# A change to a kernel

A Trainium2 kernel in raw Bass. Each change is traced through the code before it is run; then its result is given, and at the end why.

## The inputs

From the reference program:

~~~python
kernel_name = 'mk_prb_d1_jaxref_r8_ab6775'
_drawn_inputs = setup_inputs
def setup_inputs(seed: int=0):
    np.random.seed(seed)
    _w = jnp.asarray
    def _L0_attn_setup():
        import jax, jax.numpy as jnp
        import numpy as np
        NUM_HEADS = 16
        PAD_ID = 0.0
        key = jax.random.key(seed)
        ks = jax.random.split(key, 9)
        B, T, C = (2, 256, 128)
        x = jax.random.normal(ks[0], (B, T, C), dtype=jnp.float32)
        lim = (6.0 / (C + C)) ** 0.5
        def w(k):
            return jax.random.uniform(k, (C, C), dtype=jnp.float32, minval=-lim, maxval=lim)
        def b(k):
            return jax.random.uniform(k, (C,), dtype=jnp.float32)
        return {'x': x, 'wq_w': w(ks[1]), 'wq_b': b(ks[2]), 'wk_w': w(ks[3]), 'wk_b': b(ks[4]), 'wv_w': w(ks[5]), 'wv_b': b(ks[6]), 'wo_w': w(ks[7]), 'wo_b': b(ks[8])}
    _L0_attn_in = _L0_attn_setup()
    def _L0_ffn_setup():
        import jax, jax.numpy as jnp
        import numpy as np
        N_EXP = 8
        TOP_K = 2
        CAPACITY_FACTOR = 1.25
        key = jax.random.key(seed)
        ks = jax.random.split(key, 5)
        B, T, D = (4, 128, 128)
        H = 4 * D
        E = N_EXP
        x = jax.random.normal(ks[0], (B, T, D), jnp.float32)
        gate_w = jax.random.normal(ks[1], (D, E), jnp.float32) * 0.02
        c_fc = jax.random.normal(ks[2], (E, D, H), jnp.float32) * 0.02
        fc_bias = jnp.zeros((E, 1, H), jnp.float32)
        c_proj = jax.random.normal(ks[3], (E, H, D), jnp.float32) * 0.02
        proj_bias = jnp.zeros((E, 1, D), jnp.float32)
        return dict(x=x, gate_w=gate_w, c_fc=c_fc, fc_bias=fc_bias, c_proj=c_proj, proj_bias=proj_bias)
    _L0_ffn_in = _L0_ffn_setup()
    _d = {'L0_attn_x': _L0_attn_in['x'], 'L0_attn_wq_w': _L0_attn_in['wq_w'], 'L0_attn_wq_b': _L0_attn_in['wq_b'], 'L0_attn_wk_w': _L0_attn_in['wk_w'], 'L0_attn_wk_b': _L0_attn_in['wk_b'], 'L0_attn_wv_w': _L0_attn_in['wv_w'], 'L0_attn_wv_b': _L0_attn_in['wv_b'], 'L0_attn_wo_w': _L0_attn_in['wo_w'], 'L0_attn_wo_b': _L0_attn_in['wo_b'], 'L0_ffn_gate_w': _L0_ffn_in['gate_w'], 'L0_ffn_c_fc': _L0_ffn_in['c_fc'], 'L0_ffn_fc_bias': _L0_ffn_in['fc_bias'], 'L0_ffn_c_proj': _L0_ffn_in['c_proj'], 'L0_ffn_proj_bias': _L0_ffn_in['proj_bias']}
    _x0 = _d['L0_attn_x']
    _d['L0_attn_x'] = jax.random.normal(jax.random.fold_in(jax.random.key(seed), 1), (8, 512, 128), dtype=_x0.dtype)
    del _x0
    return _d
def setup_inputs(seed=0):
    import zlib
    import numpy as np
    out = dict(_drawn_inputs(seed))
    spreads = {'L0_ffn_fc_bias': (0.0, 0.625), 'L0_ffn_proj_bias': (0.0, 0.1)}
    factors = {'L0_attn_wk_b': 8.0}
    for name, (base, spread) in spreads.items():
        noise = np.random.default_rng([zlib.crc32(name.encode()), seed]).standard_normal(out[name].shape)
        drawn = base * np.exp(spread * noise) if base else spread * noise
        out[name] = jnp.asarray(drawn.astype(out[name].dtype))
    for name, factor in factors.items():
        out[name] = (out[name] * factor).astype(out[name].dtype)
    return out
~~~

## The kernel

This version passes the check below. Parts that the changes do not touch are left out, as marked.

~~~python
from contextlib import ExitStack
import concourse.bass as bass
from concourse import mybir
from concourse.alu_op_type import AluOpType as ALU
F32 = mybir.dt.float32
F32R = mybir.dt.float32r
I32 = mybir.dt.int32
ACT = mybir.ActivationFunctionType
AX = mybir.AxisListType
P = 128
B, T, C = 8, 512, 128
H, DH = 16, 8
E, TOPK = 8, 2
HID = 4 * C
N = B * T
CAP = int(1.25 * N * TOPK / E)
SLOTS = E * CAP
NT = N // P
TT = T // P
# ... lines 20 to 23 left out
MASKED = -float(2 ** 100)
UH = 8
UNITS = H // UH
GROUPS = 2 * TT
GB = UNITS * GROUPS
HALVES = 2 * UNITS
ROWS = 4 * DH
TAIL = 2 * ROWS
MASKROW = TAIL + 4
BIGSLOT = 4.0 * SLOTS
CH = [(0, 512), (512, 512), (1024, 256)]
NCH = len(CH)
KN = TOPK * NT
# ... lines 37 to 43 stand in the diff
D_EXPERTS_FROM = D_FIRST + EXPERTS_FROM * D_TURN + D_TURN
class Count:
    def __init__(self, base=0):
        self.base, self.local, self.turn, self.per = base, 0, None, 0
    def enter(self, turn, per):
        self.base, self.local = self.base + self.local, 0
        self.turn, self.per = turn, per
    def leave(self, turns):
        assert self.local == self.per, (self.local, self.per)
        self.base, self.local, self.turn = self.base + turns * self.per, 0, None
# ... lines 54 to 57 left out
    def value(self, k=0):
        if self.turn is None:
            return self.least(k)
        return self.turn * self.per + self.least(k)
def build(nc, x, wq, wk, wv, gate, wo, bq, bk, bv, bo, c_fc, fcb, c_proj, pjb, ident_d, prefix_d, keys_d, tail_d, out):
    with ExitStack() as ctx:
        def sb(name, shape, dt=F32):
            return ctx.enter_context(nc.sbuf_tensor(name, shape, dt))
        def ps(name):
            return ctx.enter_context(nc.psum_tensor(name, [P, 512], F32))
        def sem(name):
            return ctx.enter_context(nc.semaphore(name))
        q_stack = nc.dram_tensor("q_stack", [B, H * ROWS, T], F32, kind="Internal").ap()
        k_stack = nc.dram_tensor("k_stack", [B, H * ROWS, T], F32, kind="Internal").ap()
        mask_row = nc.dram_tensor("mask_row", [B, T], F32, kind="Internal").ap()
        slot_x = nc.dram_tensor("slot_x", [SLOTS, C], F32, kind="Internal").ap()
        slot_y = nc.dram_tensor("slot_y", [SLOTS, C], F32, kind="Internal").ap()
        ident = sb("ident", [P, P])
# ... lines 76 to 82 stand in the diff
        bv_s, bo_s = sb("bv_s", [P, C]), sb("bo_s", [P, C])
        acc = sb("acc", [P, NT, C])
        xn_all = sb("xn_all", [P, NT, C])
# ... lines 86 to 91 stand in the diff
        nmax = [sb(f"nmax{q}", [P, TT, 4]) for q in range(2)]
        nmhl = [sb(f"nmhl{q}", [P, TT, 4, 2], F32R) for q in range(2)]
        nmT = [sb(f"nmT{q}", [8, T], F32R) for q in range(2)]
        pv_s = sb("pv_s", [P, T])
        rsum = sb("rsum", [P, TT, 4, 2])
        attn = sb("attn", [P, TT, C])
        attnT = sb("attnT", [C, T])
        hid = sb("hid", [P, HC, CAP])
        xe = sb("xe", [P, ST, C])
        xeT = sb("xeT", [C, CAP])
# ... lines 102 to 106 left out
        hid_f = hid[:, :, :].rearrange("p a b -> p (a b)")
        parts = {(w, q): hid_f[:, (2 * w + q) * 2 * T:(2 * w + q + 1) * 2 * T].rearrange("p (s t) -> p s t", s=2)
                 for w in range(2) for q in range(2)}
        xst = [xe[:, TT * q:TT * (q + 1), :] for q in range(2)]
        xT = [xeT[:, T * q:T * (q + 1)] for q in range(2)]
        stats = [sb(f"stats{q}", [P, TT, 6]) for q in range(2)]
        mv = [sb(f"mv{q}", [P, TT, 2]) for q in range(2)]
        var = [sb(f"var{q}", [P, TT]) for q in range(2)]
        std = [sb(f"std{q}", [P, TT]) for q in range(2)]
        rstd = [sb(f"rstd{q}", [P, TT]) for q in range(2)]
        mrow = [sb(f"mrow{q}", [1, T], F32R) for q in range(2)]
        logit = sb("logit", [P, NT, E])
        r_eq = sb("r_eq", [P, NT, E])
        r_key = sb("r_key", [P, NT, E])
        top = sb("top", [P, TOPK, NT])
        kmax = sb("kmax", [P, NT])
# ... lines 123 to 130 stand in the diff
        wgt = sb("wgt", [P, KN])
        slot_f = sb("slot_f", [P, KN])
        put_f = sb("put_f", [P, KN])
        put_i = sb("put_i", [P, KN], I32)
        get_i = sb("get_i", [P, KN], I32)
        bA = [ps(f"bA{n}") for n in range(4)]
        bD = [ps(f"bD{n}") for n in range(2)]
        bPV = ps("bPV")
        bX = ps("bX")
        s_const = sem("s_const")
        s_fill = sem("s_fill")
        s_rows = sem("s_rows")
        s_xin = [sem("s_xin0"), sem("s_xin1")]
# ... lines 144 to 151 stand in the diff
        s_lo = sem("s_lo")
        s_vg = sem("s_vg")
        s_ve = sem("s_ve")
        s_mask = sem("s_mask")
        s_wr = [sem("s_wr0"), sem("s_wr1")]
        s_hot = sem("s_hot")
# ... lines 158 to 164 stand in the diff
        s_st = sem("s_st")
        s_exp = sem("s_exp")
        s_pv = sem("s_pv")
        s_pvo = sem("s_pvo")
        s_d = sem("s_d")
        s_dd = sem("s_dd")
# ... lines 171 to 173 left out
        s_nq = [sem("s_nq0"), sem("s_nq1")]
        s_vaug = sem("s_vaug")
        s_w = [sem("s_w0"), sem("s_w1")]
        s_xe = sem("s_xe")
        s_up = sem("s_up")
# ... lines 179 to 185 stand in the diff
        out_v = out.rearrange("(n p) c -> p n c", p=P)
        slot_x_v = slot_x.rearrange("(e s p) c -> e p s c", s=ST, p=P)
        slot_y_v = slot_y.rearrange("(e s p) c -> e p s c", s=ST, p=P)
        def rows(t, b, k=0, n=TT):
            return t[:, bass.ds(b * TT + k, n), :]
        def wait(eng, s, value):
            if not isinstance(value, int) or value > 0:
                eng.wait_ge(s, value)
        def each_batch(eng, step):
            for q in range(2):
                step(q, q)
            with eng.Fori(1, B // 2) as i:
                for q in range(2):
                    step(i * 2 + q, q)
        def each_turn(eng, counts, turn):
            for start, end, experts in ((0, EXPERTS_FROM, False), (EXPERTS_FROM, EXPERTS_TO, True)):
                with eng.Fori(start, end) as b:
                    for c, per, more in counts:
                        c.enter(b - start if start else b, per + more * experts)
                    turn(b, experts, False)
                for c, _, _ in counts:
# ... lines 207 to 224 stand in the diff
                pk = parts[1, q]
                dq = q_stack[b].rearrange("(c r s) t -> c r (s t)", r=2, s=2)
                dk = k_stack[b].rearrange("(c s) t -> c s t", s=4)
                sp.dma_start(dq, pq[:, None, :].to_broadcast([P, 2, 2 * T])).then_inc(s_wr[q], 16)
                for s in range(2):
# ... lines 230 to 244 stand in the diff
                ks = k_stack[b].rearrange("(pair e r) t -> e r pair t", e=2, r=ROWS)
                kd = K[u][:, 4 * q:4 * q + 4, :].bitcast(F32).rearrange("p (pair e) t -> p e pair t", e=2)
                sp.dma_start(Q[u][0:2 * ROWS, 2 * q:2 * q + 2, :].bitcast(F32), qs[:, pair0:pair0 + 2, :]).then_inc(s_load[u][q], 16)
                for e in range(2):
                    sp.dma_start(kd[e * ROWS:(e + 1) * ROWS, e, :, :], ks[e, :, pair0:pair0 + 2, :]
                                 ).then_inc(s_load[u][q], 16)
                sp.dma_start(K[u][MASKROW:MASKROW + 1, 4 * q:4 * q + 4, :].bitcast(F32),
                             mask_row[bass.ds(b, 1), None, :].to_broadcast([1, 4, T])).then_inc(s_load[u][q], 16)
                sp.dma_start(Q[u][TAIL:TAIL + 4, 2 * q:2 * q + 2, :].bitcast(F32), zeros4[:].bitcast(F32)).then_inc(s_load[u][q], 16)
            def max_rows(u, q, m):
                sp.wait_ge(s_ne, m + 1)
# ... lines 256 to 267 stand in the diff
                sp.dma_start(xe[:], slot_x_v[e]).then_inc(s_xe, 16)
            def load_experts(b):
                e = b * 2 - 2 * EXPERTS_FROM
                sp.wait_ge(s_put, KN * 16)
                load_rows(e)
                for q in range(2):
                    sp.dma_start(wfc[q][:], c_fc[e + q]).then_inc(s_w[q], 16)
                    sp.dma_start(wpj[q][:], c_pj_v[e + q]).then_inc(s_w[q], 16)
                    sp.dma_start(fcb_s[q][:], fcb[e + q]).then_inc(s_w[q], 16)
                    sp.dma_start(pjb_s[q][:], pjb[e + q].to_broadcast([P, C])).then_inc(s_w[q], 16)
            def experts(b):
                for q in range(2):
                    e = b * 2 - 2 * EXPERTS_FROM + q
                    before = (b - EXPERTS_FROM) * (D_TURN + D_EXPERTS) + D_EXPERTS_FROM + q * 2 * NCH
                    if q == 0:
                        sp.wait_ge(s_dd, before + NCH)
                        load_rows(e + 1)
                    sp.wait_ge(s_dd, before + 2 * NCH)
                    sp.dma_start(slot_y_v[e], ye[:]).then_inc(s_slot, 16)
            c_pj_v = c_proj.rearrange("e (h p) c -> e p h c", p=P)
            def turn(b, with_experts, last):
# ... lines 289 to 296 left out
                sp.wait_ge(s_st, through + 4 * 4)
                load_quad(b + 1, 0, 0)
                sp.wait_ge(s_st, through + 4 * 8)
                load_quad(b + 1, 0, 1)
                max_rows(1, 1, m + 1)
                sp.wait_ge(s_st, through + 4 * 12)
                load_quad(b + 1, 1, 0)
                max_rows(0, 0, m + 2)
                sp.wait_ge(s_st, through + 4 * 16)
                load_quad(b + 1, 1, 1)
                max_rows(0, 1, m + 3)
                if with_experts:
                    experts(b)
            each_turn(sp, [], turn)
            for b in range(B):
                sp.wait_ge(s_comb, b + 1)
                sp.dma_start(rows(out_v, b), rows(acc, b)).then_inc(s_out, 16)
# ... lines 314 to 340 stand in the diff
                    pool.indirect_dma_start(slot_x, bass.IndirectOffsetOnAxis(ap=put_i[:, col:col + 1], axis=0),
                                            xn_all[:, n, :], None, bounds_check=SLOTS - 1, oob_is_err=False
# ... lines 343 to 358 stand in the diff
                wait(act, s_wr[q], (b - q) * (WR_DMAS * 16 // 2))
                for w, bias in ((0, bq_s), (1, bk_s)):
# ... lines 361 to 381 stand in the diff
                nc.scalar.copy(nmT[q][:], bX[0:8, :]).then_inc(s_ne, 1)
            def group(b, g):
                n = b * GB + g
                for h in range(4):
                    act.wait_ge(s_st, n * 4 + h + 1)
                    if h == 0:
                        wait(act, s_pv, n - 1)
                    nc.scalar.activation(probs[:, (g % 2) * 4 + h, :], bA[h][:], ACT.Exp, scale=SCALE).then_inc(s_exp, 1)
# ... lines 390 to 392 left out
            def sums(unit):
                act.wait_ge(s_pv, (unit + 1) * GROUPS)
                nc.scalar.copy(pv_s[:], bPV[:]).then_inc(s_pvo, 1)
            def experts(b):
                for q in range(2):
                    e = b * 2 - 2 * EXPERTS_FROM + q
                    for hc in range(HC):
                        for c, (c0, w) in enumerate(CH):
                            k = hc * NCH + c
                            act.wait_ge(s_up, e * (HC * NCH) + k + 1)
                            nc.scalar.activation(hid[:, hc, c0:c0 + w], bA[k % 4][:, 0:w], ACT.Gelu,
                                                 bias=fcb_s[q][:, hc:hc + 1]).then_inc(s_ge, 1)
# ... lines 405 to 407 left out
            def turn(b, with_experts, last):
                for g in range(4, GB):
                    if last and g == 12:
                        for h in range(4):
                            act.wait_ge(s_st, (b * GB + g) * 4 + h + 1)
                            if h == 0:
                                act.wait_ge(s_pv, b * GB + g - 1)
# ... lines 415 to 431 left out
        def _(dve):
            chain = [0]
            def link(ins):
                ins.then_inc(s_chain, 1)
                chain[0] += 1
                dve.wait_ge(s_chain, chain[0])
            F = 3
            def norm(b, q):
                dve.wait_ge(s_xin[q], (b - q) * 8 + 16)
# ... lines 441 to 449 left out
                nc.vector.tensor_scalar(var[q][:], mv[q][:, :, 1], EPS, None, ALU.add).then_inc(s_var, 1)
# ... lines 451 to 453 left out
                wait(dve, s_tp, b - 1)
                wait(dve, s_copy, b - 1)
                for k in range(TT):
                    last = nc.vector.tensor_scalar(xst[q][:, k, :], rows(acc, b, k, 1).rearrange("p n c -> p (n c)"),
                                                   mv[q][:, k, 0:1], rstd[q][:, k:k + 1], ALU.subtract, ALU.mult)
                last.then_inc(s_xn, 1)
            def late(b, q):
                for w, bias in ((0, bq_s), (1, bk_s)):
# ... lines 462 to 493 stand in the diff
            dve.wait_ge(s_ve, 2 * B)
            for k in range(TOPK):
                link(nc.vector.tensor_reduce(top[:, k, :], lg, AX.X, ALU.max))
                link(nc.vector.tensor_tensor(r_eq[:], lg, top[:, k, :, None].to_broadcast(wide), ALU.is_equal))
                link(nc.vector.tensor_tensor(r_key[:], r_eq[:], keys[:, None, 0:E].to_broadcast(wide), ALU.mult))
                link(nc.vector.tensor_reduce(kmax[:], r_key[:], AX.X, ALU.max))
                ins = nc.vector.tensor_tensor(hot_k[:, k], r_key[:], kmax[:, :, None].to_broadcast(wide), ALU.is_equal)
                if k == TOPK - 1:
                    ins.then_inc(s_hot, 1)
                else:
                    link(ins)
# ... lines 505 to 534 stand in the diff
            def chained(ins):
                ins.then_inc(s_chain, 1)
                own.step()
                dve.wait_ge(s_chain, own.value())
            def bank():
                return bD[d.least() % 2]
            def take():
                dve.wait_ge(s_d, d.value(1))
            def scores_max(s):
                q, head = (s // 4) % 2, s % 4
                for k in range(TT):
                    take()
                    nc.vector.tensor_reduce(nmax[q][:, k, head:head + 1], bank()[:], AX.X, ALU.max, negate=True
                                            ).then_inc(s_dd, 1)
                    d.step()
                if head == 3:
                    dve.wait_ge(s_dd, d.value())
                    chained(nc.vector.tensor_copy(nmhl[q][:, :, :, 0], nmax[q][:]))
                    nc.vector.tensor_tensor(nmhl[q][:, :, :, 1], nmax[q][:], nmhl[q][:, :, :, 0].bitcast(F32), ALU.subtract
# ... lines 554 to 563 stand in the diff
                src = bank()[:].rearrange("p (k c) -> p k c", c=P)
                sums = bank()[:].rearrange("p (kg c) -> p kg c", c=32)[:, :, 2 * DH:2 * DH + 2]
                chained(nc.vector.reciprocal(rsum[:].rearrange("p k g q -> p (k g) q"), sums))
                for q in range(2):
                    o = attn[:, :, u * 64 + q * 32:u * 64 + (q + 1) * 32].rearrange("p k (g c) -> p k g c", c=DH)
                    i0 = src.rearrange("p k (g c) -> p k g c", c=32)[:, :, :, DH * q:DH * (q + 1)]
                    last = nc.vector.tensor_tensor(o, i0, rsum[:, :, :, q:q + 1].to_broadcast([P, TT, 4, DH]), ALU.mult)
                last.then_inc(s_dd, 1)
                d.step()
            def take_attnT():
# ... lines 574 to 583 stand in the diff
                    e = b * 2 - 2 * EXPERTS_FROM + q
                    for (c0, w) in CH:
                        take()
                        nc.vector.tensor_copy(xeT[:, c0:c0 + w], bank()[:, 0:w]).then_inc(s_dd, 1)
                        d.step()
                    dve.wait_ge(s_slot, e * 16 + 16)
                    for (c0, w) in CH:
                        take()
                        k0, nk = c0 // P, w // P
                        nc.vector.tensor_tensor(ye[:, k0:k0 + nk, :], bank()[:, 0:w].rearrange("p (k c) -> p k c", c=C),
# ... lines 594 to 608 stand in the diff
                    fill_v(b)
                if not last or g < GROUPS:
                    scores_max(g % GROUPS)
                if g == 1 and not first:
# ... lines 613 to 615 left out
                if g == 3 and not first:
                    take_out(b - 1)
                if g == GROUPS + 1:
                    normalise(0)
            for s in range(GROUPS):
                scores_max(s)
            for g in range(4):
                group(0, g, first=True)
# ... lines 624 to 644 stand in the diff
                pe.wait_ge(s_xT, b + 1)
                for w, weights in ((0, wq_s), (1, wk_s)):
                    wait(pe, s_lo, b * 2 - 1 + w)
                    nc.tensor.matmul(bA[2 + w][:], weights[:], xT[q], start=True, stop=True).then_inc(s_qk, 1)
                for h in range(2):
                    wait(pe, s_ve, b * 2 - 1 + h)
                    for n in range(2):
                        k = 2 * h + n
                        last = nc.tensor.matmul(bD[h][:, n * (C + E):(n + 1) * (C + E)], xT[q][:, k * P:(k + 1) * P], wvg_s[:],
# ... lines 654 to 666 stand in the diff
            pe.wait_ge(s_hot, 1)
            hot_f = hot[:].rearrange("p n e -> p (n e)")
            nc.tensor.matmul(bX[:], prefix[:], hot_f, start=True, stop=True)
            nc.tensor.matmul(bPV[:], ones[:], hot_f, start=True, stop=True).then_inc(s_rank, 1)
            d = Count()
            def free():
                if d.turn is not None or d.least() >= 2:
                    pe.wait_ge(s_dd, d.value(-1))
                return bD[d.least() % 2]
            def done(ins):
                ins.then_inc(s_d, 1)
                d.step()
            def scores_for_max(b, u, s, first, n):
                q = s // 4
                if s % 4 == 0 and first == 0:
                    pe.wait_ge(s_load[u][q], b * (LOAD_DMAS * 16) + LOAD_DMAS * 16)
                for k in range(first, first + n):
                    done(nc.tensor.matmul(free()[:], Q[u][:, s // 2, k * P:(k + 1) * P], K[u][:, s, :], start=True, stop=True))
            def maxima(m, q):
                pe.wait_ge(s_nm, m + 1)
                wait(pe, s_ne, m)
# ... lines 688 to 691 left out
            def scores(b, g, first, n):
                u, q, j = g // GROUPS, (g % GROUPS) // 4, g % 4
                if j == 0 and first == 0:
                    pe.wait_ge(s_nq[q], (b * UNITS + u) * 32 + 32)
                for h in range(first, first + n):
                    wait(pe, s_exp, (b * GB + g) * 4 - 3 + h)
                    nc.tensor.matmul(bA[h][:], K[u][:, 4 * q + h, j * P:(j + 1) * P], Q[u][:, 2 * q + h // 2, :],
                                     start=True, stop=True).then_inc(s_st, 1)
            def with_v(b, g):
# ... lines 701 to 705 left out
                if g % GROUPS == 0:
                    wait(pe, s_pvo, b * UNITS + u)
# ... lines 708 to 717 left out
            def output_sums(b, u):
                pe.wait_ge(s_pvo, b * UNITS + u + 1)
                turned(lambda k: pv_s[:, k * P:(k + 1) * P])
            def project(since=TT):
                pe.wait_ge(s_dd, d.value(-since))
# ... lines 723 to 727 left out
            def attn_turned():
                pe.wait_ge(s_dd, d.value(-TT))
# ... lines 730 to 755 left out
            def experts(b):
                pe.wait_ge(s_exp, b * (4 * GB) + 4 * (GB + 4))
                for q in range(2):
# ... lines 759 to 765 left out
                    for hc in range(HC):
                        for c, (c0, w) in enumerate(CH):
                            k = hc * NCH + c
                            if hc == 0:
                                pe.wait_ge(s_dd, chunks[c])
# ... lines 771 to 775 left out
                    for (c0, w) in CH:
                        to = free()
                        for k in range(w // P):
                            for hc in range(HC):
                                last = nc.tensor.matmul(to[:, k * P:(k + 1) * P], hid[:, hc, c0 + k * P:c0 + (k + 1) * P],
# ... lines 781 to 791 stand in the diff
            for g in range(4):
                group(0, g, first=True)
            def turn(b, with_experts, last):
                for g in range(4, GB):
                    group(b, g, last)
                if last:
                    with_v(b, GB - 2)
                    with_v(b, GB - 1)
                    output_sums(b, 1)
                    pe.wait_ge(s_dd, d.value())
# ... lines 802 to 809 left out
def kernel(L0_attn_x, L0_attn_wq_w, L0_attn_wq_b, L0_attn_wk_w, L0_attn_wk_b, L0_attn_wv_w, L0_attn_wv_b, L0_attn_wo_w,
           L0_attn_wo_b, L0_ffn_gate_w, L0_ffn_c_fc, L0_ffn_fc_bias, L0_ffn_c_proj, L0_ffn_proj_bias):
    import numpy as np
    import concourse.bacc as bacc
# ... lines 814 to 823 stand in the diff
        "wq": turned(L0_attn_wq_w), "wk": turned(L0_attn_wk_w), "wv": turned(L0_attn_wv_w),
        "gate": np.asarray(L0_ffn_gate_w), "wo": turned(L0_attn_wo_w),
        "bq": np.asarray(L0_attn_wq_b).reshape(C, 1), "bk": np.asarray(L0_attn_wk_b).reshape(C, 1),
        "bv": np.asarray(L0_attn_wv_b).reshape(1, C), "bo": np.asarray(L0_attn_wo_b).reshape(1, C),
        "c_fc": np.asarray(L0_ffn_c_fc),
        "fcb": np.ascontiguousarray(np.asarray(L0_ffn_fc_bias).reshape(E, HC, P).transpose(0, 2, 1)),
        "c_proj": np.asarray(L0_ffn_c_proj), "pjb": np.asarray(L0_ffn_proj_bias),
        "ident": np.eye(P, dtype=np.float32),
        "prefix": np.triu(np.ones((P, P), np.float32), 1),
        "keys": np.tile(keys, (P, 1)),
# ... lines 834 to 845 left out
~~~

## The check

Each version is built for the chip and then run in the instruction-level simulator with its race detector on. The run must end, and the outputs must be finite and agree with the reference within bounds. A version can fail by a data race, a semaphore race, a deadlock, NaN or inf, wrong values, a read of memory that it has not written, or a refusal by the build. The simulator fills memory that was never written with NaN and refuses most reads of bytes that still belong to an earlier tile.

## Change 1, to the kernel above

~~~diff
--- before.py
+++ after.py
@@ -37,7 +37,8 @@
 EXPERTS_FROM, EXPERTS_TO = 2, 6
 assert 2 * (EXPERTS_TO - EXPERTS_FROM) == E
 N_CONST = 13
-WR_DMAS, LOAD_DMAS, ZERO_DMAS = 4, 5, 4
+WR_DMAS, LOAD_DMAS = 4, 5
+ZERO_DMAS, ROW_DMAS = 5, 6
 D_FIRST = (GROUPS + 4) * TT
 D_TURN = GB * TT + 4
 D_EXPERTS = 2 * 2 * NCH
@@ -76,7 +77,6 @@
         prefix = sb("prefix", [P, P])
         ones = sb("ones", [P, P])
         keys = sb("keys", [P, 2 * E])
-        tail = sb("tail", [P, 3])
         wq_s, wk_s, wo_s = sb("wq_s", [C, C]), sb("wk_s", [C, C]), sb("wo_s", [C, C])
         wvg_s = sb("wvg_s", [C, C + E])
         bq_s, bk_s = sb("bq_s", [C, 1]), sb("bk_s", [C, 1])
@@ -86,6 +86,8 @@
         v_all = sb("v_all", [P, NT, C])
         K = [sb(f"K{u}", [P, UH, T], F32R) for u in range(UNITS)]
         Q = [sb(f"Q{u}", [P, UH // 2, T], F32R) for u in range(UNITS)]
+        total = sb("total", [P, KN, E])
+        tail = sb("tail", [5, 2, T])
         zeros4 = sb("zeros4", [4, 2, T], F32R)
         probs = sb("probs", [P, 8, T])
         v_aug = sb("v_aug", [P, TT, H, 32])
@@ -123,8 +125,6 @@
         hot = sb("hot", [P, KN, E])
         scan = sb("scan", [P, KN, E])
         rank = sb("rank", [P, KN, E])
-        r_at = sb("r_at", [P, KN])
-        r_base = sb("r_base", [P, KN])
         keep = sb("keep", [P, KN])
         gap = sb("gap", [P, NT])
         prob = sb("prob", [P, KN])
@@ -144,8 +144,8 @@
         s_var = sem("s_var")
         s_std = sem("s_std")
         s_xn = sem("s_xn")
+        s_tp = sem("s_tp")
         s_copy = sem("s_copy")
-        s_tp = sem("s_tp")
         s_xT = sem("s_xT")
         s_qk = sem("s_qk")
         s_hi = sem("s_hi")
@@ -158,7 +158,10 @@
         s_rank = sem("s_rank")
         s_gap = sem("s_gap")
         s_gexp = sem("s_gexp")
-        s_route = sem("s_route")
+        s_ranks = sem("s_ranks")
+        s_scan = sem("s_scan")
+        s_prob = sem("s_prob")
+        s_slots = sem("s_slots")
         s_put = sem("s_put")
         s_chain = sem("s_chain")
         s_load = [[sem(f"s_load{u}{q}") for q in range(2)] for u in range(UNITS)]
@@ -179,7 +182,7 @@
         s_ge = sem("s_ge")
         s_zero = sem("s_zero")
         s_slot = sem("s_slot")
-        s_get = [sem(f"s_get{n}") for n in range(4)]
+        s_get = [sem(f"s_get{b}") for b in range(B)]
         s_comb = sem("s_comb")
         s_out = sem("s_out")
         x_v = x.rearrange("(n p) c -> p n c", p=P)
@@ -207,18 +210,24 @@
                     c.leave(end - start)
             for b in range(EXPERTS_TO, B):
                 turn(b, False, b == B - 1)
+        def gathered(b, n):
+            n += (b % 4) * TOPK * TT
+            return xn_all[:, n, :] if b < 4 else hid_f[:, n * C:(n + 1) * C]
         block = ctx.enter_context(nc.Block())
         @block.sync
         def _(sp):
-            for t, src in ((ident, ident_d), (wq_s, wq), (wk_s, wk), (bq_s, bq), (bk_s, bk), (tail, tail_d),
-                           (prefix, prefix_d), (keys, keys_d), (wo_s, wo)):
+            def load_x(b, q):
+                sp.dma_start(rows(acc, b), rows(x_v, b)).then_inc(s_xin[q], 16)
+            load_x(0, 0)
+            load_x(1, 1)
+            for t, src in ((ident, ident_d), (wq_s, wq), (bq_s, bq), (wk_s, wk), (bk_s, bk)):
                 sp.dma_start(t[:], src).then_inc(s_const, 16)
             sp.dma_start(wvg_s[:, 0:C], wv).then_inc(s_const, 16)
             sp.dma_start(wvg_s[:, C:C + E], gate).then_inc(s_const, 16)
             sp.dma_start(bv_s[:], bv.to_broadcast([P, C])).then_inc(s_const, 16)
             sp.dma_start(bo_s[:], bo.to_broadcast([P, C])).then_inc(s_const, 16)
-            def load_x(b, q):
-                sp.dma_start(rows(acc, b), rows(x_v, b)).then_inc(s_xin[q], 16)
+            for t, src in ((tail, tail_d), (prefix, prefix_d), (keys, keys_d), (wo_s, wo)):
+                sp.dma_start(t[:], src).then_inc(s_const, 16)
             def write_stacks(b, q):
                 sp.wait_ge(s_lo, b * 2 + 2)
                 pq = parts[0, q].rearrange("p s t -> p (s t)")
@@ -230,15 +239,11 @@
                     sp.dma_start(dk[:, 2 * s:2 * s + 2, :], pk[:, s:s + 1, :].to_broadcast([P, 2, T])).then_inc(s_wr[q], 16)
                 sp.wait_ge(s_mask, b + 1)
                 sp.dma_start(mask_row[bass.ds(b, 1), :], mrow[q][:].bitcast(F32)).then_inc(s_wr[q], 16)
-            load_x(0, 0)
-            load_x(1, 1)
             with sp.Fori(0, B // 2 - 1) as i:
                 for q in range(2):
                     sp.wait_ge(s_xn, i * 2 + q + 1)
                     load_x(i * 2 + q + 2, q)
                     write_stacks(i * 2 + q, q)
-            for q in range(2):
-                write_stacks(B - 2 + q, q)
             def load_quad(b, u, q):
                 pair0 = u * (UH // 2) + 2 * q
                 qs = q_stack[b].rearrange("(pair r) t -> r pair t", r=2 * ROWS)
@@ -256,12 +261,17 @@
                 for pair in range(2):
                     sp.dma_start(Q[u][TAIL:TAIL + 4, 2 * q + pair, :].bitcast(F32),
                                  nmT[q][4 * pair:4 * pair + 4, :].bitcast(F32)).then_inc(s_nq[q], 16)
-            sp.wait_ge(s_rows, 1)
+            sp.wait_ge(s_rows, ROW_DMAS * 16)
+            for q in range(2):
+                sp.wait_ge(s_wr[q], (B // 2 - 1) * WR_DMAS * 16)
+            for q in range(2):
+                load_quad(0, 0, q)
+            write_stacks(B - 2, 0)
+            for q in range(2):
+                load_quad(0, 1, q)
+            write_stacks(B - 1, 1)
             for q in range(2):
                 sp.wait_ge(s_wr[q], B // 2 * WR_DMAS * 16)
-            for u in range(UNITS):
-                for q in range(2):
-                    load_quad(0, u, q)
             for q in range(2):
                 max_rows(0, q, q)
             def load_rows(e):
@@ -314,27 +324,61 @@
             sp.wait_ge(s_out, B * 16)
         @block.gpsimd
         def _(pool):
-            nc.gpsimd.memset(probs[:], 0.0).then_inc(s_fill, 1)
-            pool.wait_ge(s_fill, 1)
-            per = SLOTS * C // P // ZERO_DMAS
-            pz = probs[:].rearrange("p a b -> p (a b)")
-            for h in range(ZERO_DMAS):
-                pool.dma_start(slot_x.rearrange("(p h r) c -> h p (r c)", p=P, h=ZERO_DMAS)[h], pz[:, 0:per]
-                               ).then_inc(s_zero, 16)
-            for t in (K[0], Q[0], K[1], Q[1]):
+            for t in (K[0], K[1], Q[0], Q[1], zeros4):
                 nc.gpsimd.memset(t[:].bitcast(F32), 0.0).then_inc(s_fill, 1)
-            nc.gpsimd.memset(v_aug[:], 0.0).then_inc(s_fill, 1)
-            nc.gpsimd.memset(zeros4[:].bitcast(F32), 0.0).then_inc(s_fill, 1)
+            pool.wait_ge(s_fill, 5)
             pool.wait_ge(s_const, N_CONST * 16)
+            for u in range(UNITS):
+                kt = K[u][TAIL:TAIL + 4, :, :].bitcast(F32).rearrange("p (pair e) t -> p e pair t", e=2)
+                for e in range(2):
+                    pool.dma_start(kt[:, e], tail[0:4, e:e + 1, :].to_broadcast([4, UH // 2, T])).then_inc(s_rows, 16)
+                pool.dma_start(Q[u][MASKROW:MASKROW + 1, :, :].bitcast(F32),
+                               tail[4:5, 0:1, :].to_broadcast([1, UH // 2, T])).then_inc(s_rows, 16)
             def front(b, q):
                 pool.wait_ge(s_xn, b + 1)
-                nc.gpsimd.tensor_copy(rows(xn_all, b), xst[q])
-                nc.gpsimd.tensor_tensor(rows(acc, b), rows(acc, b), bo_s[:, None, :].to_broadcast([P, TT, C]),
-                                        ALU.add).then_inc(s_copy, 1)
+                pool.wait_ge(s_xT, b + 1)
+                wait(pool, s_wr[q], (b - q) * (WR_DMAS * 16 // 2))
+                nc.gpsimd.tensor_tensor(rows(acc, b), rows(acc, b), bo_s[:, None, :].to_broadcast([P, TT, C]), ALU.add)
+                nc.gpsimd.tensor_scalar(mrow[q][:], xT[q][0:1, :], 0.0, MASKED, ALU.is_equal, ALU.mult).then_inc(s_mask, 1)
             each_batch(pool, front)
-            pool.wait_ge(s_route, 1)
+            per = SLOTS * C // P // ZERO_DMAS
+            zeros = v_aug[:].rearrange("p j h c -> p (j h c)")
+            assert per == TT * H * 32
+            nc.gpsimd.memset(v_aug[:], 0.0).then_inc(s_fill, 1)
+            pool.wait_ge(s_fill, 6)
+            for h in range(ZERO_DMAS):
+                pool.dma_start(slot_x.rearrange("(p h r) c -> h p (r c)", p=P, h=ZERO_DMAS)[h], zeros).then_inc(s_zero, 16)
+            pool.wait_ge(s_zero, ZERO_DMAS * 16)
+            for q in range(2):
+                va = v_aug[:].rearrange("p j (u r) c -> p (j u) r c", u=UNITS)
+                nc.gpsimd.memset(va[:, :, 4 * q:4 * q + 4, 16 + q], 1.0).then_inc(s_fill, 1)
+            steps = [0]
+            def link(ins):
+                ins.then_inc(s_slots, 1)
+                steps[0] += 1
+                pool.wait_ge(s_slots, steps[0])
+            pool.wait_ge(s_ranks, 1)
+            pool.wait_ge(s_scan, 1)
+            flat = [t[:].rearrange("p n e -> p (n e)") for t in (scan, total, rank, hot)]
+            link(nc.gpsimd.tensor_tensor(flat[0], flat[0], flat[1], ALU.subtract))
+            link(nc.gpsimd.tensor_tensor(flat[2], flat[0], flat[2], ALU.add))
+            nc.gpsimd.tensor_tensor(scan[:], hot[:], keys[:, None, E:2 * E].to_broadcast([P, KN, E]), ALU.mult)
+            link(nc.gpsimd.tensor_tensor(flat[2], flat[2], flat[3], ALU.mult))
+            for half in (4, 2, 1):
+                nc.gpsimd.tensor_tensor(rank[:, :, 0:half], rank[:, :, 0:half], rank[:, :, half:2 * half], ALU.add)
+                link(nc.gpsimd.tensor_tensor(scan[:, :, 0:half], scan[:, :, 0:half], scan[:, :, half:2 * half], ALU.add))
+            r_at, r_base = rank[:, :, 0], scan[:, :, 0]
+            link(nc.gpsimd.tensor_scalar(keep[:], r_at, float(CAP), None, ALU.is_lt))
+            link(nc.gpsimd.tensor_tensor(slot_f[:], r_at, keep[:], ALU.mult))
+            link(nc.gpsimd.tensor_tensor(slot_f[:], slot_f[:], r_base, ALU.add))
+            nc.gpsimd.tensor_copy(get_i[:], slot_f[:])
+            link(nc.gpsimd.tensor_scalar(put_f[:], keep[:], -BIGSLOT, BIGSLOT, ALU.mult, ALU.add))
+            link(nc.gpsimd.tensor_tensor(put_f[:], put_f[:], slot_f[:], ALU.add))
+            pool.wait_ge(s_prob, 1)
+            nc.gpsimd.tensor_tensor(wgt[:], prob[:], keep[:], ALU.mult)
+            link(nc.gpsimd.tensor_copy(put_i[:], put_f[:]))
+            pool.wait_ge(s_zero, ZERO_DMAS * 16)
             pool.wait_ge(s_copy, B)
-            pool.wait_ge(s_zero, ZERO_DMAS * 16)
             for k in range(TOPK):
                 for n in range(NT):
                     col = k * NT + n
@@ -343,16 +387,14 @@
                                             ).then_inc(s_put, 16)
             pool.wait_ge(s_slot, E * 16 + 16)
             for b in range(B):
-                if b >= 4:
-                    pool.wait_ge(s_comb, b - 3)
                 for k in range(TOPK):
                     for n in range(TT):
                         col = k * NT + b * TT + n
-                        pool.indirect_dma_start(xn_all[:, (b % 4) * 2 * TT + k * TT + n, :], None, slot_y,
+                        pool.indirect_dma_start(gathered(b, k * TT + n), None, slot_y,
                                                 bass.IndirectOffsetOnAxis(ap=get_i[:, col:col + 1], axis=0),
-                                                bounds_check=SLOTS - 1, oob_is_err=False).then_inc(s_get[b % 4], 16)
-            for n in range(4):
-                pool.wait_ge(s_get[n], (B // 4) * TOPK * TT * 16)
+                                                bounds_check=SLOTS - 1, oob_is_err=False).then_inc(s_get[b], 16)
+            for b in range(B):
+                pool.wait_ge(s_get[b], TOPK * TT * 16)
         @block.scalar
         def _(act):
             def high(b, q):
@@ -361,21 +403,31 @@
                     act.wait_ge(s_qk, b * 2 + w + 1)
                     nc.scalar.activation(parts[w, q][:, 0, :].bitcast(F32R), bA[2 + w][:], ACT.Identity, bias=bias[:]
                                          ).then_inc(s_hi, 1)
+            def values(b):
+                for h in range(2):
+                    act.wait_ge(s_vg, b * 2 + h + 1)
+                    pv = bD[h][:, 0:2 * (C + E)].rearrange("p (n c) -> p n c", n=2)
+                    nc.scalar.copy(rows(v_all, b, 2 * h, 2), pv[:, :, 0:C])
+                    nc.scalar.copy(rows(logit, b, 2 * h, 2), pv[:, :, C:C + E]).then_inc(s_ve, 1)
             def front(b, q):
                 act.wait_ge(s_var, b + 1)
                 nc.scalar.activation(std[q][:], var[q][:], ACT.Sqrt).then_inc(s_std, 1)
+                if not isinstance(b, int) or b > 0:
+                    high(b - 1, 1 - q)
+                    values(b - 1)
                 act.wait_ge(s_tp, b + 1)
                 wait(act, s_vg, (b - 1) * 2)
                 wait(act, s_mask, b - 1)
                 nc.scalar.copy(xT[q], bA[q][:]).then_inc(s_xT, 1)
-                if not isinstance(b, int) or b > 0:
-                    high(b - 1, 1 - q)
-            act.wait_ge(s_const, N_CONST * 16)
+                nc.scalar.copy(rows(xn_all, b), xst[q]).then_inc(s_copy, 1)
             each_batch(act, front)
             high(B - 1, 1)
+            values(B - 1)
             act.wait_ge(s_gap, 1)
             nc.scalar.activation(gap[:], gap[:], ACT.Exp).then_inc(s_gexp, 1)
-            act.wait_ge(s_zero, ZERO_DMAS * 16)
+            act.wait_ge(s_rank, 1)
+            nc.scalar.copy(rank[:].rearrange("p n e -> p (n e)"), bX[:])
+            nc.scalar.copy(total[:].rearrange("p n e -> p (n e)"), bPV[:]).then_inc(s_ranks, 1)
             def maxima(m, q, k):
                 act.wait_ge(s_nt, m + 1)
                 wait(act, s_nq[q], k * 32)
@@ -462,32 +514,15 @@
                     dve.wait_ge(s_hi, b * 2 + w + 1)
                     nc.vector.scalar_tensor_tensor(out=parts[w, q][:, 1, :].bitcast(F32R), in0=bA[2 + w][:], scalar=bias[:],
                                                    in1=parts[w, q][:, 0, :], op0=ALU.add, op1=ALU.subtract).then_inc(s_lo, 1)
-                nc.vector.tensor_scalar(mrow[q][:], xT[q][0:1, :], 0.0, MASKED, ALU.is_equal, ALU.mult).then_inc(s_mask, 1)
-                for h in range(2):
-                    dve.wait_ge(s_vg, b * 2 + h + 1)
-                    pv = bD[h][:, 0:2 * (C + E)].rearrange("p (n c) -> p n c", n=2)
-                    nc.vector.tensor_tensor(rows(v_all, b, 2 * h, 2), pv[:, :, 0:C], bv_s[:, None, :].to_broadcast([P, 2, C]),
-                                            ALU.add)
-                    nc.vector.tensor_copy(rows(logit, b, 2 * h, 2), pv[:, :, C:C + E]).then_inc(s_ve, 1)
             def front(b, q):
                 norm(b, q)
                 if not isinstance(b, int) or b > 0:
                     late(b - 1, 1 - q)
             nc.vector.memset(ones[:], 1.0).then_inc(s_slot, 16)
-            dve.wait_ge(s_const, N_CONST * 16)
             each_batch(dve, front)
             late(B - 1, 1)
             chain[0] = B * F
-            dve.wait_ge(s_fill, 7)
-            for u in range(UNITS):
-                kt = K[u][TAIL:P, :, :].rearrange("p (pair e) t -> p e pair t", e=2)
-                for e in range(2):
-                    nc.vector.tensor_scalar(kt[:, e], kt[:, e].bitcast(F32), tail[TAIL:P, e:e + 1], None, ALU.add)
-                nc.vector.tensor_scalar(Q[u][TAIL:P, :, :], Q[u][TAIL:P, :, :].bitcast(F32), tail[TAIL:P, 2:3], None, ALU.add)
-            for q in range(2):
-                va = v_aug[:].rearrange("p j (u r) c -> p (j u) r c", u=UNITS)
-                last = nc.vector.memset(va[:, :, 4 * q:4 * q + 4, 16 + q], 1.0)
-            last.then_inc(s_rows, 1)
+            dve.wait_ge(s_const, N_CONST * 16)
             lg = logit[:]
             hot_k = hot[:].rearrange("p (k n) e -> p k n e", k=TOPK)
             wide = [P, NT, E]
@@ -505,30 +540,15 @@
                     link(nc.vector.scalar_tensor_tensor(out=lg, in0=hot_k[:, k], scalar=MASKED, in1=lg, op0=ALU.mult,
                                                         op1=ALU.add))
             nc.vector.tensor_tensor(gap[:], top[:, 1, :], top[:, 0, :], ALU.subtract).then_inc(s_gap, 1)
-            dve.wait_ge(s_rank, 1)
-            total = bPV[:].rearrange("p (n e) -> p n e", e=E)
-            for e in range(E):
-                ins = nc.vector.tensor_tensor_scan(scan[:, :, e], ones[:, 0:KN], total[:, :, e], 0.0, ALU.mult, ALU.add)
-            link(ins)
-            link(nc.vector.tensor_tensor(scan[:], scan[:], total, ALU.subtract))
-            link(nc.vector.tensor_tensor(rank[:], scan[:], bX[:].rearrange("p (n e) -> p n e", e=E), ALU.add))
-            dve.wait_ge(s_hot, 1)
-            link(nc.vector.tensor_tensor(rank[:], rank[:], hot[:], ALU.mult))
-            nc.vector.tensor_reduce(r_at[:], rank[:], AX.X, ALU.add)
-            link(nc.vector.tensor_tensor(scan[:], hot[:], keys[:, None, E:2 * E].to_broadcast([P, KN, E]), ALU.mult))
-            nc.vector.tensor_reduce(r_base[:], scan[:], AX.X, ALU.add)
-            link(nc.vector.tensor_scalar(keep[:], r_at[:], float(CAP), None, ALU.is_lt))
-            link(nc.vector.tensor_tensor(slot_f[:], r_at[:], keep[:], ALU.mult))
-            link(nc.vector.tensor_tensor(slot_f[:], slot_f[:], r_base[:], ALU.add))
-            nc.vector.tensor_copy(get_i[:], slot_f[:])
-            link(nc.vector.tensor_scalar(put_f[:], keep[:], -BIGSLOT, BIGSLOT, ALU.mult, ALU.add))
-            link(nc.vector.tensor_tensor(put_f[:], put_f[:], slot_f[:], ALU.add))
-            nc.vector.tensor_copy(put_i[:], put_f[:]).then_inc(s_route, 1)
             dve.wait_ge(s_gexp, 1)
             link(nc.vector.tensor_scalar(kmax[:], gap[:], 1.0, None, ALU.add))
             link(nc.vector.reciprocal(prob[:, 0:NT], kmax[:]))
-            link(nc.vector.tensor_tensor(prob[:, NT:KN], prob[:, 0:NT], gap[:], ALU.mult))
-            link(nc.vector.tensor_tensor(wgt[:], prob[:], keep[:], ALU.mult))
+            nc.vector.tensor_tensor(prob[:, NT:KN], prob[:, 0:NT], gap[:], ALU.mult).then_inc(s_prob, 1)
+            dve.wait_ge(s_rank, 1)
+            totals = bPV[:].rearrange("p (n e) -> p n e", e=E)
+            for e in range(E):
+                last = nc.vector.tensor_tensor_scan(scan[:, :, e], ones[:, 0:KN], totals[:, :, e], 0.0, ALU.mult, ALU.add)
+            last.then_inc(s_scan, 1)
             d = Count()
             own = Count()
             own.step(chain[0])
@@ -554,10 +574,16 @@
                                             ).then_inc(s_nm, 1)
             def fill_v(b):
                 wait(dve, s_pv, b * GB)
+                if isinstance(b, int) and b == 0:
+                    dve.wait_ge(s_fill, 8)
                 va = v_aug[:].rearrange("p j (u r) c -> p (j u) r c", u=UNITS)
                 vs = rows(v_all, b).rearrange("p j (u r c) -> p (j u) r c", u=UNITS, c=DH)
+                bias = bv_s[:].rearrange("p (u r c) -> p u r c", u=UNITS, c=DH)
                 for q in range(2):
-                    last = nc.vector.tensor_copy(va[:, :, 4 * q:4 * q + 4, DH * q:DH * (q + 1)], vs[:, :, 4 * q:4 * q + 4, :])
+                    for j in range(TT):
+                        last = nc.vector.tensor_tensor(va[:, j * UNITS:(j + 1) * UNITS, 4 * q:4 * q + 4, DH * q:DH * (q + 1)],
+                                                       vs[:, j * UNITS:(j + 1) * UNITS, 4 * q:4 * q + 4, :],
+                                                       bias[:, :, 4 * q:4 * q + 4, :], ALU.add)
                 last.then_inc(s_vaug, 1)
             def normalise(u):
                 take()
@@ -574,10 +600,10 @@
                 take()
                 nc.vector.tensor_copy(attnT[:], bank()[:]).then_inc(s_dd, 1)
                 d.step()
-            def take_out(b):
+            def take_out(b, done=s_dd):
                 take()
                 nc.vector.tensor_tensor(rows(acc, b), bank()[:].rearrange("p (k c) -> p k c", c=C), rows(acc, b), ALU.add
-                                        ).then_inc(s_dd, 1)
+                                        ).then_inc(done, 1)
                 d.step()
             def experts(b):
                 for q in range(2):
@@ -594,15 +620,17 @@
                                                 pjb_s[q][:, None, :].to_broadcast([P, nk, C]), ALU.add).then_inc(s_dd, 1)
                         d.step()
             def combine(b):
-                dve.wait_ge(s_get[b % 4], (b // 4 + 1) * TOPK * TT * 16)
+                dve.wait_ge(s_get[b], TOPK * TT * 16)
                 for k in range(TOPK):
                     for n in range(TT):
                         t, col = b * TT + n, k * NT + b * TT + n
-                        last = nc.vector.scalar_tensor_tensor(out=acc[:, t, :], in0=xn_all[:, (b % 4) * 2 * TT + k * TT + n, :],
+                        last = nc.vector.scalar_tensor_tensor(out=acc[:, t, :], in0=gathered(b, k * TT + n),
                                                               scalar=wgt[:, col:col + 1], in1=acc[:, t, :], op0=ALU.mult,
                                                               op1=ALU.add)
-                    if k == 0:
+                    if k == 0 or b == B - 1:
                         chained(last)
+                if b == B - 1:
+                    return
                 last.then_inc(s_comb, 1)
             def group(b, g, last=False, first=False):
                 if g == 2:
@@ -624,21 +652,18 @@
             def turn(b, with_experts, last):
                 for g in range(4, GB):
                     group(b, g, last)
-                    if last and g >= GB - (B - 2):
-                        combine(g - (GB - (B - 2)))
+                    if last and g >= GB - B:
+                        combine(g - (GB - B))
                 if last:
                     normalise(1)
                     take_attnT()
-                    take_out(b)
+                    take_out(b, s_comb)
                     return
                 for g in range(4):
                     group(b + 1, g)
                 if with_experts:
                     experts(b)
             each_turn(dve, [(d, D_TURN, D_EXPERTS), (own, HALVES + UNITS, 0)], turn)
-            dve.wait_ge(s_dd, d.value())
-            for b in range(B - 2, B):
-                combine(b)
         @block.tensor
         def _(pe):
             def products(b, q):
@@ -654,13 +679,13 @@
                                                 start=True, stop=True)
                     last.then_inc(s_vg, 1)
             def front(b, q):
+                if not isinstance(b, int) or b > 0:
+                    products(b - 1, 1 - q)
                 pe.wait_ge(s_xn, b + 1)
                 wait(pe, s_xT, b - 1)
                 for k in range(TT):
                     last = nc.tensor.transpose(bA[q][:, k * P:(k + 1) * P], xst[q][:, k, :], ident[:])
                 last.then_inc(s_tp, 1)
-                if not isinstance(b, int) or b > 0:
-                    products(b - 1, 1 - q)
             pe.wait_ge(s_const, N_CONST * 16)
             each_batch(pe, front)
             products(B - 1, 1)
@@ -781,11 +806,11 @@
                                                         wpj[q][:, hc, :], start=(hc == 0), stop=(hc == HC - 1))
                         done(last)
             pe.wait_ge(s_ve, 2 * B)
-            pe.wait_ge(s_rows, 1)
             for s in range(GROUPS):
                 scores_for_max(0, 0, s, 0, TT)
                 if s == 4:
-                    pe.wait_ge(s_route, 1)
+                    pe.wait_ge(s_ranks, 1)
+                    pe.wait_ge(s_scan, 1)
                     maxima(0, 0)
             pe.wait_ge(s_xT, B)
             pe.wait_ge(s_lo, 2 * B)
@@ -814,10 +839,10 @@
     from concourse.bass_utils import run_bass_kernel_spmd
     def turned(w):
         return np.ascontiguousarray(np.asarray(w).T)
-    tail = np.zeros((P, 3), np.float32)
-    tail[TAIL:TAIL + 2, 0] = 1.0
-    tail[TAIL + 2:TAIL + 4, 1] = 1.0
-    tail[MASKROW, 2] = 1.0
+    tail = np.zeros((5, 2, T), np.float32)
+    tail[0:2, 0] = 1.0
+    tail[2:4, 1] = 1.0
+    tail[4] = 1.0
     keys = np.concatenate([E - np.arange(E), CAP * np.arange(E)]).astype(np.float32)
     ins = {
         "x": np.asarray(L0_attn_x).reshape(N, C),
~~~

### Trace

1. Hunks in order.
- `ZERO_DMAS` becomes 5; new `ROW_DMAS` = 6.
- `tail` becomes [5, 2, T]; new `total`; `r_at`, `r_base` removed.
- Semaphores: `s_route` replaced by `s_ranks`, `s_scan`, `s_prob`, `s_slots`; eight `s_get`.
- `gathered`: rows of `xn_all` for b < 4, of `hid_f` otherwise.
- SP: x loads first; batch 0's `load_quad` moved ahead of the last two `write_stacks`; `s_rows` counts DMAs.
- Pool: memsets of K, Q, `zeros4`; tail rows by DMA; `mrow`; `slot_x` zeroed from `v_aug`; routing arithmetic; gathers without the `s_comb` wait.
- ACT: `values` (bD to `v_all`, `logit`), copy into `xn_all`, copies bX to `rank` and bPV to `total`; waits on `s_const` and `s_zero` removed.
- DVE: `s_const` wait moved later; scan of bPV; bias added in `fill_v`; `combine` of all eight batches in the last turn; last `take_out` increments `s_comb`.
- PE: `products` before the transposes; `s_rows` wait removed; waits on `s_ranks`, `s_scan`.
- Host: new `tail` array.

2. Space. `total` adds 64·8·4 = 2048 bytes a partition, `tail` 2·512·4 = 4096, less 12 and 2·256 removed: 5620 bytes more. Several allocations are left out, so the total cannot be formed.

3. Constants. SP issues 5 + 4 + 4 = 13 DMAs, matching `N_CONST`. ACT lost its wait: does `high` read `bq_s` early? It waits `s_qk`, incremented by PE after `pe.wait_ge(s_const, N_CONST * 16)`. DVE `late` waits `s_hi`, which follows from that. The left-out body of `norm` is not traced. Both printed readers are covered.

4. Tail rows. Two units × (2 + 1) DMAs = 6 = `ROW_DMAS`. They follow `pool.wait_ge(s_fill, 5)` for the five memsets and the `s_const` wait. Shapes: `kt[:, e]` is [4, 4, T], source broadcast [4, 4, T]; both sides F32 by bitcast. Values: K rows 64, 65 are 1 for e = 0, rows 66, 67 for e = 1, Q row 68 is 1, as before. PE lost `s_rows`, but it waits `s_load`, whose DMAs SP issues after `sp.wait_ge(s_rows, ROW_DMAS * 16)`. That chain holds.

5. Front loop, new order. PE `front(1)`: `products(0)` needs `s_xT` ≥ 1. ACT `front(0)` gives it after `s_tp` ≥ 1. ACT `front(1)`: `high(0)` needs `s_qk` 1, 2; the second matmul waits `s_lo` ≥ 0 (skipped); `values(0)` needs `s_vg` 1, 2, whose `s_ve` waits are −1 and 0. For b = 3: `products(2)` waits `s_lo` 3, 4, given by `late(1)` in DVE `front(2)`, and `s_ve` 3, 4 from `values(1)` in ACT `front(2)`. ACT `front(3)` waits `s_mask` ≥ 2; Pool `front(1)` needs only `s_xn` 2 and `s_xT` 2. `high(2)` waits `s_wr[0]` ≥ 2·32 = 64, needing `write_stacks(0)`, which needs `s_lo` 2 and `s_mask` 1. At the end, `write_stacks(7, 1)` needs `s_lo` 16 and `s_mask` 8, both reachable. No cycle appears.

6. Front hazards. ACT reads `xst[q]` for `xn_all` after `s_tp` ≥ b+1, which follows `s_xn`; DVE rewrites it after `wait(dve, s_copy, b - 1)`. `mrow[q]` is rewritten after `s_wr[q]` ≥ (b−q)·32, the full count of earlier batches of that parity. `xT[q]` is rewritten after `s_mask` ≥ b−1. Pool's add on `acc` carries no increment of its own; the next Pool instruction increments `s_mask`, and the next writer (`take_out`, or for the last batch `combine`) lies behind `s_mask`, `s_wr`, `s_load`. The old code signalled on the add itself; this is an indirect order and stays a minor doubt.

7. SP waits on `s_wr`. The loop writes batches 0 to 5, three per parity: 3·4·16 = 192 = `(B // 2 - 1) * WR_DMAS * 16`. No later increment is issued before those waits. Final 256 after batches 6 and 7. Counts agree.

8. Zeroing. per = 10240·128/128/5 = 2048 = 4·16·32; the assert holds. `s_fill` reaches 6, then the ones are set after `s_zero` ≥ 80, giving 7 and 8; `fill_v(0)` waits 8. ACT's removed `s_zero` wait guarded `probs`, which no DMA reads any more.

9. bPV after the rank matmul. PE: `nc.tensor.matmul(bPV[:], ones[:], hot_f, start=True, stop=True).then_inc(s_rank, 1)`. Two readers now follow it.
- ACT: `act.wait_ge(s_rank, 1)`, copy of `bX[:]`, then `nc.scalar.copy(total[:]..., bPV[:]).then_inc(s_ranks, 1)`.
- DVE: `dve.wait_ge(s_rank, 1)`, then eight `tensor_tensor_scan` reading `totals[:, :, e]`, a view of `bPV[:]`, all 128 partitions.
Does anything order the two? Before its scans DVE waits `s_gexp`, which ACT increments on the Exp, earlier than both copies; DVE never waits `s_ranks` here. ACT does not wait `s_scan`. Only Pool and PE wait for both, afterwards. ACT goes from the Exp to a 512-column copy of bX and then bPV, while DVE does three small ops and then eight scans, so the reads are also close in time. The Trainium skill, "PSUM — Partial Sum Buffer", states that two engines on one bank and quadrant at once raise a collision, a ScalarE read against a VectorE read included. In the old code DVE alone read bPV at this stage. This is an unordered PSUM bank conflict on every schedule.

10. Pool routing. All operands (`scan`, `total`, `rank`, `hot`, `keys`, `prob`) are in SBUF. The first link reads `scan`; the unlinked `scan = hot * keys` follows the link that read `flat[0]`. Its result is read after the next link, by an instruction on the same partitions. The halving 4, 2, 1 sums eight columns into column 0. `wgt` and `get_i` are unlinked but precede the linked `put_i` copy. Their readers come later than step 9.

11. Final turn. GB = 16, so `combine(0..7)` runs at g = 8..15. `s_comb` gets 7 from batches 0 to 6 and the eighth from `take_out(b, s_comb)`. `gathered(7, 7)`: n = 7 + 24 = 31, columns to 4096 of `hid_f`. Gathers wait `s_slot` ≥ 144, after the last expert's `ye`, hence after the last reads of `hid`. Lines 802 to 809, which may wait on `s_dd`, are left out. All this lies far after step 9.

12. Weighing. The fault printed in full is the pair of unordered reads of bPV by ACT and DVE after `s_rank`; it arises before the attention loop and on every schedule. A build refusal (space, a GpSimd operand) would come earlier but is not shown by any line. The forecast is a data race, as a PSUM bank conflict on bPV.

Verdict before the run: it fails with a data race (chance of passing: 17 in 100).

### Result

The version failed with a data race.

~~~text
PsumBankConflict: PSUM bank conflict (core 0): Activation READ(bPV) and the earlier DVE READ(bPV) both use PSUM bank 6, partitions 0-31, and nothing orders them: the earlier instruction is DVE instruction #160 and engine Activation is only synchronized with DVE instructions through #149.
Prior Instruction I-2663 : DVE TensorScalarPtr out=[dt.float32@scan_set+7:[[512, 128], [8, 64]]] in=[dt.float32@ones_set:[[128, 128], [1, 64]], 0, dt.float32@bPV_set+7:[[512, 128], [8, 64]]] op0=AluOpType.mult reverse0=False op1=AluOpType.add reverse1=False apply_transpose=False is_tensor_scalar_addr=False is_scalar_tensor_tensor=True is_tensor_tensor_scan=True negate_second_output=False  update:S[s_scan]++1
Current Instruction I-1196 : ACT TensorCopy out=[dt.float32@total_set:[[512, 128], [1, 512]]] in=[dt.float32@bPV_set:[[512, 128], [1, 512]]]  update:S[s_ranks]++1
~~~

## Trying a fix

Step 9 found this fault: `Activation READ(bPV)`, the copy that increments `s_ranks`, meets the `DVE READ(bPV)` scan, instruction #160, which increments `s_scan`; both use bank 6. Activation is synchronized with DVE only through #149. One repair is to order the readers; DVE waiting `s_ranks` suffices.

~~~diff
--- before.py
+++ after.py
@@ -545,5 +545,5 @@
             link(nc.vector.reciprocal(prob[:, 0:NT], kmax[:]))
             nc.vector.tensor_tensor(prob[:, NT:KN], prob[:, 0:NT], gap[:], ALU.mult).then_inc(s_prob, 1)
-            dve.wait_ge(s_rank, 1)
+            dve.wait_ge(s_ranks, 1)
             totals = bPV[:].rearrange("p (n e) -> p n e", e=E)
             for e in range(E):
~~~

The scans now start after both ACT copies, and `s_ranks` also carries the order after the rank matmul. ACT needs only `s_gap` and `s_rank` by then, both given before the DVE wait, so no cycle arises. No count or space changes. PE and Pool already wait for both semaphores before reusing the data or bank. The remaining risk is a later fault hidden by this one, in the Pool routing, the gathers into `hid_f` or left-out lines. Chance of passing: 79 in 100.

The patched version passed the check.

The run confirms that the scans may follow both ACT copies without a deadlock; the patched version was not run on a chip. The patch cures the fault. It gives up the overlap of the scans with the harmless copy of `bX[:]`; an ACT wait on `s_scan` just before the copy of `bPV[:]` would keep it. "both given before the DVE wait" is loose for `s_rank`: PE gives it, after `s_hot`, which DVE gives before that wait.

## Why change 1 failed

Two engines may not use one PSUM bank and quadrant at once, reads included; the rule comes from the message and agrees with the Trainium skill, "PSUM — Partial Sum Buffer". In the original kernel DVE was the only reader of the bank at this stage. A chip would be harmed whenever the reads overlap: that page reports a collision error and mostly wrong data, here expert counts used for routing.

The trace in hindsight. The forecast was right, and step 9 decided it. Step 1 is wrong on one detail that does not bear on the failure: only unit 0's `load_quad` calls precede both of the last two `write_stacks`; unit 1's come after `write_stacks(B - 2, 0)`.

Step 2 could not form the space total; steps 3 and 11 flagged left-out lines. The failing run got past the build, which settles step 12's doubt on space and GpSimd operands. Pool's add on `acc` without its own increment (step 6) and the unlinked Pool ops (step 10) stand in the patched version too. The simulator accepted them, which settles nothing about the chip.

To carry over. When a change moves a PSUM evacuation to another engine, list every engine that reads or writes that bank after the producer's semaphore. That semaphore alone does not order two readers on different engines with each other, and a ScalarE read and a VectorE read of one bank and quadrant collide when they overlap in time.
